# A change to a kernel

A Trainium2 kernel in raw Bass. Each change is traced through the code before it is run; then its result is given, and at the end why.

## The inputs

The reference program's inputs, by name, type and shape:

~~~text
L0_attn_x: float32 [4, 2048, 256]
L0_attn_rkv_w: float32 [1536, 256]
L0_attn_out_w: float32 [256, 512]
L0_attn_time_decay: float32 [256]
L0_attn_time_first: float32 [256]
L0_attn_time_decay_rev: float32 [256]
L0_attn_time_first_rev: float32 [256]
L0_ffn_gate_w: float32 [32, 256]
L0_ffn_gate_b: float32 [32]
L0_ffn_w1: float32 [32, 257, 1024]
L0_ffn_w2: float32 [32, 1025, 256]
L1_attn_wq: float32 [256, 256]
L1_attn_wk: float32 [256, 256]
L1_attn_wv: float32 [256, 256]
L1_ffn_router_prob: float32 [4, 512, 4]
L1_ffn_norm_w: float32 [256]
L1_ffn_norm_b: float32 [256]
L1_ffn_q_w: float32 [256, 256]
L1_ffn_q_b: float32 [256]
L1_ffn_k_w: float32 [256, 256]
L1_ffn_k_b: float32 [256]
L1_ffn_v_w: float32 [256, 256]
L1_ffn_v_b: float32 [256]
L1_ffn_o_w: float32 [256, 256]
L1_ffn_o_b: float32 [256]
~~~

## The kernel

This version passes the check below. Parts that the changes do not touch are left out, as marked.

~~~python
from contextlib import ExitStack
import concourse.bass as bass
from concourse import mybir
F32 = mybir.dt.float32
F32R = mybir.dt.float32r
ALU = mybir.AluOpType
ACT = mybir.ActivationFunctionType
AX_X = mybir.AxisListType.X
P = 128
B, T, D = 4, 2048, 256
TOK = B * T
GT = 512
J = GT // P
# ... lines 14 to 16 left out
def wait(eng, sem, value, step=None):
    if isinstance(value, int):
        if value > 0:
            eng.wait_ge(sem, value)
        return
    eng.wait_ge(sem, value)
    if step is not None:
        eng.sem_inc(step, 1)
# ... lines 25 to 37 left out
    def __init__(self, eng, sem, per_round, step=None):
        self.eng, self.sem, self.per, self.step = eng, sem, per_round, step
# ... lines 40 to 48 left out
    def link(self, ins, apart=False):
# ... lines 50 to 60 left out
    def sb(self, name, shape, dt=F32):
        return self.ctx.enter_context(self.nc.sbuf_tensor(f"{self.tag}_{name}", shape, dt))
    def ps(self, name, shape, dt=F32):
        return self.ctx.enter_context(self.nc.psum_tensor(f"{self.tag}_{name}", shape, dt))
    def sem(self, name):
        self.sems.append(self.nc.alloc_semaphore(name=f"{self.tag}_{name}"))
        return self.sems[-1]
def group(v, g):
    if isinstance(g, int):
        return v[g]
    n = len(v.shape)
    axes = " ".join("abcdef"[:n - 1])
    return v[bass.ds(g, 1)].rearrange(f"o {axes} -> (o a) {' '.join('abcdef'[1:n - 1])}")
def tokens(ap):
    return ap.rearrange("(g j p) n -> g p j n", j=J, p=P)
# ... lines 76 to 80 left out
        ins = nc.vector.bn_stats(stats[:, j, :], src[:, j, :])
    ch.link(ins, apart=True)
    for j in range(J):
        ins = nc.vector.bn_aggr(mv[:, j, :], stats[:, j, :])
# ... lines 85 to 88 left out
def ln_apply(nc, src, mv, rstd, dst):
    for j in range(J):
        ins = nc.vector.tensor_scalar(dst[:, j, :], src[:, j, :], mv[:, j, 0:1], rstd[:, j:j + 1],
                                      ALU.subtract, ALU.mult)
    return ins
def phase_norm_x(nc, x_v, ident_d, xnT_d):
    NX = 4
    with ExitStack() as ctx:
        m = Mem(nc, ctx, "nx")
        X = [m.sb(f"X{u}", [P, J, D]) for u in range(NX)]
# ... lines 99 to 103 left out
        RS = [m.sb(f"RS{u}", [P, J]) for u in range(2)]
# ... lines 105 to 108 left out
        const_ld, half_set, stat, var, eps, rs, xn_done, turned, xt = (m.sem(n) for n in (
            "const_ld", "half_set", "stat", "var", "eps", "rs", "xn_done", "turned", "xt"))
# ... lines 111 to 113 left out
        def _(sp):
            for g in range(NG):
                wait(sp, xn_done, g - NX + 1)
                sp.dma_start(X[g % NX][:, :, :], group(x_v, g)).then_inc(x_ld[g % NX], 16)
# ... lines 118 to 120 left out
        def _(pool):
            nc.gpsimd.memset(nhalf[:, :], -0.5).then_inc(half_set, 1)
            pool.wait_ge(half_set, 1)
            for g in range(NG):
                wait(pool, var, g + 1)
                nc.gpsimd.tensor_scalar(VE[g % 2][:, :], MV[g % 2][:, :, 1], EPS, None, ALU.add).then_inc(eps, 1)
                wait(pool, eps, g + 1)
                wait(pool, xn_done, g - 1)
                nc.gpsimd.tensor_tensor(RS[g % 2][:, :], VE[g % 2][:, :], nhalf[:, :], ALU.pow).then_inc(rs, 1)
# ... lines 130 to 142 left out
        def _(act):
            for g in range(NG):
# ... lines 145 to 149 left out
                act.dma_start(group(out_v, g), XT[u][:, :, :]).then_inc(t_st[u], 16)
# ... lines 151 to 153 left out
        def _(dve):
            def stats(g):
                wait(dve, x_ld[g % NX], 16 * (g // NX + 1))
                for j in range(J):
                    ins = nc.vector.bn_stats(ST[g % 2][:, j, :], X[g % NX][:, j, :])
                ins.then_inc(stat, 1)
                wait(dve, stat, g + 1)
                for j in range(J):
                    ins = nc.vector.bn_aggr(MV[g % 2][:, j, :], ST[g % 2][:, j, :])
                ins.then_inc(var, 1)
            def normed(g):
                wait(dve, rs, g + 1)
                wait(dve, turned, g - 1)
                for j in range(J):
                    ins = nc.vector.tensor_scalar(XN[g % 2][:, j, :], X[g % NX][:, j, :], MV[g % 2][:, j, 0:1],
                                                  RS[g % 2][:, j:j + 1], ALU.subtract, ALU.mult)
# ... lines 170 to 196 left out
def phase_attention(nc, tag, H, DH, scale, qk_d, v_d, out_d, ident_d, units=None):
# ... lines 198 to 269 left out
    with ExitStack() as ctx:
# ... lines 271 to 347 left out
        def _(sp):
# ... lines 349 to 360 left out
            def load(it, s):
# ... lines 362 to 364 left out
                for h in HALVES:
                    for k, part in enumerate((0, 0, 1)):
                        if it > 0:
                            sp.dma_start(QT[u][h + k * DH:h + (k + 1) * DH, :].bitcast(F32),
                                         group(qk_d[0, part], it)).then_inc(loaded[u], 16)
                    for k, part in enumerate((0, 1, 0)):
                        sp.dma_start(KT[u][h + k * DH:h + (k + 1) * DH, :].bitcast(F32),
                                     group(qk_d[1, part], it)).then_inc(loaded[u], 16)
                sp.dma_start(VS[u][:, :, :], group(v_d, it)).then_inc(loaded[u], 16)
# ... lines 374 to 380 left out
            def store(it, s):
                wait(sp, norm_done, it + 1, sp_step)
                if TWO:
                    sp.dma_start(out_d[it // H][:, :, it % H * DH:(it % H + 1) * DH], O[s % 2][:, :, :]).then_inc(ostored[s % 2], 16)
                    return
                for c, (bh, e) in enumerate(units[it]):
                    sp.dma_start(out_d[bh][:, e * W:(e + 1) * W],
                                 O[s % 2][c * DH:(c + 1) * DH, :]).then_inc(ostored[s % 2], 16)
# ... lines 389 to 405 left out
            def window(n, s):
# ... lines 407 to 410 left out
                if not isinstance(n, int) or n > 0:
                    store(n - 1, s + NBUF - 1)
# ... lines 413 to 415 left out
            store(N - 1, N - 1)
# ... lines 417 to 419 left out
        def _(pool):
# ... lines 421 to 432 left out
            def normalise_turned(it, s):
# ... lines 434 to 437 left out
                nc.gpsimd.tensor_tensor(out, fo[:, :, :, 0:DH],
                                        REC[s % 2][:, :, :].to_broadcast([P, W // P, NCH, DH]),
                                        ALU.mult).then_inc(norm_done, 1)
# ... lines 441 to 572 left out
        def _(act):
            if TWO:
                for h in HALVES:
                    for k, part in enumerate((0, 0, 1)):
                        act.dma_start(QT[0][h + k * DH:h + (k + 1) * DH, :].bitcast(F32),
                                      group(qk_d[0, part], 0)).then_inc(loaded[0], 16)
# ... lines 579 to 581 left out
            def exps(it, s, t):
# ... lines 583 to 588 left out
                nc.scalar.activation(PB[:, t % NPB, :], SP_[r][:, :],
                                     ACT.Exp, scale=scale).then_inc(exp_done, 1)
# ... lines 591 to 603 left out
            def put_sums(it):
# ... lines 605 to 608 left out
                nc.scalar.activation(L[:, :], LS[:, :], ACT.Exp, scale=-1.0).then_inc(rec_done, 1)
# ... lines 610 to 631 left out
        def _(dve):
# ... lines 633 to 649 left out
            def normalise(it, s):
# ... lines 651 to 653 left out
                nc.vector.tensor_tensor(O[s % 2][:, :], L[:, :], AVS[s % 2][:, :],
                                        ALU.mult).then_inc(norm_done, 1)
# ... lines 656 to 680 left out
def phase_wkv(nc, xnT_d, wT_d, decay_d, first_d, ident_d, ycat_d):
# ... lines 682 to 687 left out
    with ExitStack() as ctx:
# ... lines 689 to 703 left out
        pv, carry, num_done, den_done, d_done, n2_done, er_min, ln_r, ln_d, s_done, n_put, g_done, y_done = (
            m.sem(n) for n in ("pv", "carry", "num_done", "den_done", "d_done", "n2_done", "er_min", "ln_r", "ln_d",
                               "s_done", "n_put", "g_done", "y_done"))
# ... lines 707 to 724 left out
        def _(sp):
# ... lines 726 to 731 left out
            def store(b, n):
                dr, h, c = UNITS[n]
                wait(sp, y_done, NU * b + n + 1)
                sp.dma_start(y_v[b][dr * CC + h, :, span(dr, c):span(dr, c) + TC],
                             Y[n % 2][:, :]).then_inc(stored[n % 2], 16)
            load(0)
            for b in range(B):
                for n in range(NU):
# ... lines 740 to 742 left out
                    store(b, n)
# ... lines 744 to 746 left out
        def _(pe):
# ... lines 748 to 763 left out
            def numerator(b, n):
                g, s = NU * b + n, n % 2
                wait(pe, y_done, g)
# ... lines 767 to 781 left out
        def _(act):
# ... lines 783 to 786 left out
            def weights(b, n):
# ... lines 788 to 794 left out
                nc.scalar.activation(timed(ER[s][:, :], dr), PQ[2][:, :], ACT.Exp, scale=-1.0).then_inc(r_got, 1)
                wait(act, dd, g + 1)
                nc.scalar.activation(E1S[s][:, :], DL[s][:, :], ACT.Relu).then_inc(relu, 1)
                nc.scalar.activation(E2S[s][:, :], DL[s][:, :], ACT.Relu, scale=-1.0).then_inc(relu, 1)
                nc.scalar.activation(RHO[s][:, :], DL[s][:, :], ACT.Relu, bias=cz[:, j:j + 1],
                                     scale=-1.0).then_inc(relu, 1)
                wait(act, relu, 3 * g + 1)
                nc.scalar.activation(E1S[s][:, :], E1S[s][:, :], ACT.Exp, scale=-1.0).then_inc(ex, 1)
                wait(act, relu, 3 * g + 2)
                nc.scalar.activation(E2S[s][:, :], E2S[s][:, :], ACT.Exp, scale=-1.0).then_inc(ex, 1)
                wait(act, relu, 3 * g + 3)
                nc.scalar.activation(RHO[s][:, :], RHO[s][:, :], ACT.Exp, bias=cap[:, 0:1],
                                     scale=-1.0).then_inc(ex, 1)
            def gain(b, n):
                g, s = NU * b + n, n % 2
                wait(act, er_min, g + 1)
                nc.scalar.activation(ER[s][:, :], ER[s][:, :], ACT.Ln, bias=one[:, 0:1]).then_inc(ln_r, 1)
                wait(act, d_done, g + 1)
                nc.scalar.activation(PD[s][:, :], PD[s][:, :], ACT.Ln).then_inc(ln_d, 1)
                wait(act, y_done, g - 1)
                wait(act, s_done, g + 1)
                nc.scalar.activation(G[s][:, :], PD[s][:, :], ACT.Exp, scale=-1.0).then_inc(g_done, 1)
# ... lines 817 to 823 left out
        def _(pool):
            for g in range(B * NU):
# ... lines 826 to 830 left out
                nc.gpsimd.tensor_tensor(EV[s][:, :], E2S[s][:, :], V[s][:, :], ALU.mult).then_inc(pv, 1)
# ... lines 832 to 834 left out
                nc.gpsimd.tensor_tensor(T2[s][:, :], RHO[s][:, :], V[s][:, :], ALU.mult).then_inc(pv, 1)
        @block.vector
        def _(dve):
            dve.wait_ge(const_ld, 64)
            dve.wait_ge(w_exp, 1)
            nc.vector.tensor_scalar(w[:, :], w[:, :], -1.0, None, ALU.mult).then_inc(w_ready, 1)
            dve.wait_ge(w_ready, 1)
            nc.vector.scalar_tensor_tensor(out=cz[:, :], in0=w[:, :], scalar=-1.0, in1=u_[:, :], op0=ALU.mult,
# ... lines 843 to 857 left out
            def alpha(b, n):
# ... lines 859 to 863 left out
                nc.vector.tensor_tensor_scan(MN[s][:, 1:TC + 1], w[:, j:j + 1].to_broadcast([P, TC]),
# ... lines 865 to 873 left out
            def sums(b, n):
# ... lines 875 to 877 left out
                nc.vector.tensor_tensor_scan(DEN[s][:, 1:TC + 1], E1S[s][:, :], E2S[s][:, :], DEN[s][:, 0:1],
                                             ALU.mult, ALU.add).then_inc(den_done, 1)
# ... lines 880 to 884 left out
                nc.vector.tensor_tensor_scan(NUM[s][:, 1:TC + 1], E1S[s][:, :], EV[s][:, :], NUM[s][:, 0:1],
                                             ALU.mult, ALU.add).then_inc(num_done, 1)
# ... lines 887 to 899 left out
            def result(b, n):
                dr, h, c = UNITS[n]
                s, g = n % 2, NU * b + n
                wait(dve, n_put, g + 1)
                wait(dve, n2_done, g + 1)
                wait(dve, g_done, g + 1)
                wait(dve, stored[s], 8 * NU * b + 16 * (n // 2))
                nc.vector.tensor_tensor(timed(Y[s][:, :], dr), NP[:, :], G[s][:, :], ALU.mult).then_inc(y_done, 1)
            for b in range(B):
                for n in range(NU):
                    alpha(b, n)
                    if back(b, n, 2):
                        result(*back(b, n, 2))
# ... lines 913 to 918 left out
            result(B - 1, NU - 2)
# ... lines 920 to 922 left out
            result(*last)
# ... lines 924 to 926 left out
def phase_gate(nc, y_d, ow_d, x_d, xnew_d, rows, lg, ident_d, gw_d, gb_d):
    E4 = T // GT
    NGR = B * E4
    NX, NC = 3, 2 * CC
    tag = "r2"
    with ExitStack() as ctx:
        m = Mem(nc, ctx, tag)
        A = [m.sb(f"A{u}", [P, NC, GT]) for u in range(2)]
        X = [m.sb(f"X{u}", [P, J, D]) for u in range(NX)]
        XT = [m.sb(f"XT{u}", [P, CC, GT]) for u in range(2)]
        OW, OC = (m.sb(q, [P, NC, D]) for q in ("OW", "OC"))
# ... lines 938 to 944 left out
        GB = m.sb("GB", [B * EXPERTS, 1])
        PA = [m.ps(f"PA{u}", [P, J, D]) for u in range(2)]
        PT = m.ps("PT", [P, CC, GT])
        PG = m.ps("PG", [B * EXPERTS, GT])
        const_ld, ow_ld, half_set, o_stat, o_var, o_cent, a_done, stat0, stat1, var0, var1, eps0, eps1, rs0, rs1 = (
            m.sem(n) for n in ("const_ld", "ow_ld", "half_set", "o_stat", "o_var", "o_cent", "a_done", "stat0",
# ... lines 951 to 959 left out
        def _(sp):
            def load_a(g):
                wait(sp, a_done, g - 1)
                sp.dma_start(A[g % 2][:, :, :], group(y_d.rearrange("q p (g t) -> g p q t", t=GT), g))\
                    .then_inc(a_ld[g % 2], 16)
            def load_x(g):
# ... lines 966 to 968 left out
                sp.dma_start(X[u][:, :, :], group(tokens(x_d), g)).then_inc(x_ld[u], 16)
            def store(g):
                wait(sp, x_sum, g + 1)
                sp.dma_start(group(held(xnew_d), g), X[g % NX][:, :, :]).then_inc(x_st[g % NX], 16)
            sp.dma_start(OW[:, :, :], ow_d.rearrange("(q p) n -> p q n", p=P)).then_inc(ow_ld, 16)
# ... lines 974 to 981 left out
            for g in range(NGR):
# ... lines 983 to 985 left out
                store(g)
# ... lines 987 to 989 left out
        def _(pool):
            nc.gpsimd.memset(nhalf[:, :], -0.5).then_inc(half_set, 1)
            pool.wait_ge(half_set, 1)
# ... lines 993 to 1008 left out
        def _(pe):
            def source(g):
# ... lines 1011 to 1013 left out
                for j in range(J):
                    for q in range(NC):
                        ins = nc.tensor.matmul(PA[u][:, j, :], A[u][:, q, j * P:(j + 1) * P], OC[:, q, :],
                                               start=(q == 0), stop=(q == NC - 1))
                ins.then_inc(a_done, 1)
# ... lines 1019 to 1047 left out
        def _(act):
# ... lines 1049 to 1056 left out
            def take_logits(g):
                es = experts_of(g)
                wait(act, gated, g + 1)
                nc.scalar.activation(lg[es, g % E4 * GT:(g % E4 + 1) * GT], PG[es, :], ACT.Identity,
                                     bias=GB[es, 0:1]).then_inc(logits, 1)
# ... lines 1062 to 1068 left out
        def _(dve):
            def stats_a(g):
                wait(dve, a_done, g + 1)
                for j in range(J):
                    ins = nc.vector.bn_stats(ST0[:, j, :], PA[g % 2][:, j, :])
# ... lines 1074 to 1078 left out
            def add(g):
# ... lines 1080 to 1082 left out
                for j in range(J):
                    ins = nc.vector.scalar_tensor_tensor(out=X[u][:, j, :], in0=PA[g % 2][:, j, :],
                                                         scalar=RS0[:, j:j + 1], in1=X[u][:, j, :],
                                                         op0=ALU.mult, op1=ALU.add)
                ins.then_inc(x_sum, 1)
            def stats_x(g):
                wait(dve, x_sum, g + 1)
                for j in range(J):
                    ins = nc.vector.bn_stats(ST1[:, j, :], X[g % NX][:, j, :])
# ... lines 1092 to 1096 left out
            def normed(g):
                wait(dve, rs1, g + 1)
                for j in range(J):
                    ins = nc.vector.tensor_scalar(rows[:, g, j, :], X[g % NX][:, j, :], MV1[:, j, 0:1],
                                                  RS1[:, j:j + 1], ALU.subtract, ALU.mult)
                ins.then_inc(xn_done, 1)
            dve.wait_ge(ow_ld, 16)
            for q in range(NC):
                ins = nc.vector.bn_stats(OST[:, q, :], OW[:, q, :])
# ... lines 1106 to 1111 left out
            for q in range(NC):
                ins = nc.vector.tensor_scalar(OC[:, q, :], OW[:, q, :], OMV[:, q, 0:1], None, ALU.subtract)
# ... lines 1114 to 1121 left out
def phase_sliced(nc, ao_d, x_d, xnew_d, scales, ident_d, w_d, bias_d, nw_d, nb_d, qk_d, v_d):
    E4 = T // GT
    NGR = B * E4
    H, DH = HEADS2, DH2
    NX = 3
    tag = "r6"
    with ExitStack() as ctx:
        m = Mem(nc, ctx, tag)
        A = [m.sb(f"A{u}", [P, J, D]) for u in range(NX)]
        X = [m.sb(f"X{u}", [P, J, D]) for u in range(NX)]
# ... lines 1132 to 1141 left out
        NW, NB = (m.sb(q, [P, CC]) for q in ("NW", "NB"))
# ... lines 1143 to 1145 left out
        BCE = m.sb("BCE", [P, E4, 2 * CC])
# ... lines 1147 to 1153 left out
        const_ld, half_set, stat0, stat1, var0, var1, eps0, eps1, rs0, rs1 = (m.sem(n) for n in (
            "const_ld", "half_set", "stat0", "stat1", "var0", "var1", "eps0", "eps1", "rs0", "rs1"))
# ... lines 1156 to 1169 left out
        def _(sp):
            def load(g):
# ... lines 1172 to 1177 left out
                sp.dma_start(X[u][:, :, :], group(held(x_d), g)).then_inc(x_ld[u], 16)
            def store(g):
                u = g % 2
                wait(sp, xs_done, g + 1)
                sp.dma_start(group(held(xnew_d), g), XS[u][:, :, :]).then_inc(xs_st[u], 16)
            def store_qkv(g):
# ... lines 1184 to 1186 left out
                for a in range(2):
                    cs, k = (CC, P) if a else (len(rows(e)), rows(e)[0])
                    wait(sp, lo_done, so_far(g, CC * a + cs - 1))
                    for part, tile in enumerate((HI, LO)):
                        out = qk[a, part].rearrange("(c p) t -> p c t", p=P)
                        sp.dma_start(out[0:k, 0:cs, e * GT:(e + 1) * GT],
                                     tile[u][0:k, CC * a:CC * a + cs, :].bitcast(F32)).then_inc(l_st[u], 16)
# ... lines 1194 to 1199 left out
            with nc.allow_non_contiguous_dma(reason="columns of features"):
                sp.dma_start(BC[:, :], bias_d[0:2].rearrange("a (c p) -> p (a c)", p=P)).then_inc(const_ld, 16)
                sp.dma_start(NW[:, :], nw_d.rearrange("(c p) -> p c", p=P)).then_inc(const_ld, 16)
                sp.dma_start(NB[:, :], nb_d.rearrange("(c p) -> p c", p=P)).then_inc(const_ld, 16)
            sp.dma_start(BV[:, :], bias_d[2].partition_broadcast(P)).then_inc(const_ld, 16)
            load(1)
            for g in range(NGR):
                if g + 2 < NGR:
                    load(g + 2)
                store(g)
# ... lines 1210 to 1216 left out
        def _(pool):
            nc.gpsimd.memset(nhalf[:, :, :], -0.5).then_inc(half_set, 1)
            pool.wait_ge(half_set, 1)
# ... lines 1220 to 1224 left out
            def scale1(g):
                wait(pool, var1, g + 1)
                nc.gpsimd.tensor_scalar(VE1[:, 0, :], MV1[:, :, 1], 1.0 + EPS, EPS * EPS, ALU.mult,
# ... lines 1228 to 1237 left out
        def _(pe):
            pe.wait_ge(const_ld, 16 * 6)
            pe.wait_ge(nb_wide, CC)
            for e in range(E4):
                ks = rows(e)
                for q in range(2 * CC):
                    for c, k in enumerate(ks):
                        nc.tensor.matmul(PO[0][:, 0, e * 2 * CC + q:e * 2 * CC + q + 1],
                                         WQ[0:k, c, q * P:(q + 1) * P], NB[0:k, c:c + 1],
# ... lines 1247 to 1284 left out
        def _(act):
            def shifted(g):
# ... lines 1287 to 1290 left out
                for j in range(J):
                    ins = nc.scalar.activation(XS[u][:, j, :], X[g % NX][:, j, :], ACT.Identity,
                                               bias=NB0[u][:, j:j + 1])
# ... lines 1294 to 1298 left out
            def high(g):
                e, u = g % E4, g % 2
                wait(act, l_st[u], 80 * (g // 2))
                for a in range(2):
                    wait(act, proj, 2 * g + a + 1)
                    for c in range(CC if a else len(rows(e))):
                        q = a * CC + c
                        nc.scalar.activation(HI[u][:, q, :], PO[a][:, c, :], ACT.Identity,
                                             bias=BCE[:, e, q:q + 1]).then_inc(hi_done, 1)
# ... lines 1308 to 1313 left out
        def _(dve):
# ... lines 1315 to 1323 left out
            def add(g):
# ... lines 1325 to 1327 left out
                for j in range(J):
                    ins = nc.vector.scalar_tensor_tensor(out=X[u][:, j, :], in0=A[u][:, j, :], scalar=RS0[:, j:j + 1],
                                                         in1=X[u][:, j, :], op0=ALU.mult, op1=ALU.add)
                ins.then_inc(x_sum, 1)
                wait(dve, xs_done, g - 1)
                nc.vector.scalar_tensor_tensor(out=NB0[g % 2][:, :], in0=MV0[:, :, 0], scalar=-1.0, in1=RS0[:, :],
                                               op0=ALU.mult, op1=ALU.mult).then_inc(nb0_done, 1)
            def stats_x(g):
                wait(dve, x_sum, g + 1)
                for j in range(J):
                    ins = nc.vector.bn_stats(ST1[:, j, :], X[g % NX][:, j, :])
# ... lines 1339 to 1343 left out
            def inner(g):
# ... lines 1345 to 1347 left out
                for j in range(J):
                    ins = nc.vector.tensor_scalar(XI[u][:, j, :], X[g % NX][:, j, :], MV1[:, j, 0:1],
                                                  scales[:, g, 0, j:j + 1], ALU.subtract, ALU.mult)
# ... lines 1351 to 1360 left out
            def values(g):
                e, u = g % E4, g % 2
                wait(dve, vproj, g + 1)
                bv = BVE[:, e, :].rearrange("p (h d) -> p h d", d=DH).unsqueeze(2).to_broadcast([P, H, J, DH])
# ... lines 1365 to 1368 left out
            for c in range(CC):
                nc.vector.tensor_copy(NBB[:, c, :], NB[:, c:c + 1].to_broadcast([P, P])).then_inc(nb_wide, 1)
            for c in range(CC):
                nc.vector.tensor_scalar(WS[:, c, :], WQ[:, c, :], NW[:, c:c + 1], None, ALU.mult).then_inc(w_scaled, 1)
            for g in range(NGR):
# ... lines 1374 to 1378 left out
                if g == 0:
                    dve.wait_ge(b_put, 1)
                    nc.vector.tensor_tensor(BCE[:, :, :],
                                            PO[0][:, 0, 0:E4 * 2 * CC].rearrange("p (e q) -> p e q", q=2 * CC),
                                            BC[:, :].unsqueeze(1).to_broadcast([P, E4, 2 * CC]),
                                            ALU.add).then_inc(b_done, 1)
                    nc.vector.tensor_tensor(BVE[:, :, :], PV[:, :, :],
                                            BV[:, :].unsqueeze(1).to_broadcast([P, E4, D]), ALU.add).then_inc(b_done, 1)
# ... lines 1387 to 1392 left out
def phase_rope(nc, routed_d, eo_d, x_d, xnew_d, ident_d, w_d, rope_d, qk_d, v_d):
    E4 = T // GT
    NGR = B * E4
    H, DH = HEADS1, DH1
    VW = 32
    NX = 3
    NBK = T // P
    tag = "r4"
    with ExitStack() as ctx:
        m = Mem(nc, ctx, tag)
        A = [m.sb(f"A{u}", [EXPERTS, GT]) for u in range(NX)]
        X = [m.sb(f"X{u}", [P, J, D]) for u in range(NX)]
        XT = [m.sb(f"XT{u}", [P, CC, GT]) for u in range(2)]
        O, OC = (m.sb(q, [EXPERTS, B, D]) for q in ("O", "OC"))
# ... lines 1407 to 1424 left out
        PA = m.ps("PA", [P, J, D])
# ... lines 1426 to 1429 left out
        const_ld, w_ld, o_ld, half_set, mean_set, vb_set, o_stat, o_var, o_cent, w_mean, w_cent, tables = (
            m.sem(n) for n in ("const_ld", "w_ld", "o_ld", "half_set", "mean_set", "vb_set", "o_stat", "o_var",
                               "o_cent", "w_mean", "w_cent", "tables"))
        a_done, stat0, stat1, var0, var1, eps0, eps1, rs0, rs1, x_sum, turned, xt, half_turned = (m.sem(n) for n in (
            "a_done", "stat0", "stat1", "var0", "var1", "eps0", "eps1", "rs0", "rs1", "x_sum", "turned", "xt",
# ... lines 1435 to 1441 left out
        def _(sp):
            def load(g):
                b, e = divmod(g, E4)
                u = g % NX
                wait(sp, a_done, g - NX + 1)
# ... lines 1447 to 1450 left out
                sp.dma_start(X[u][:, :, :], group(held(x_d), g)).then_inc(x_ld[u], 16)
            def store(g):
                wait(sp, x_sum, g + 1)
                sp.dma_start(group(held(xnew_d), g), X[g % NX][:, :, :]).then_inc(x_st[g % NX], 16)
# ... lines 1455 to 1473 left out
            for g in range(NGR):
                if g + 2 < NGR:
                    load(g + 2)
                store(g)
# ... lines 1478 to 1486 left out
        def _(pool):
            nc.gpsimd.memset(nhalf[:, :], -0.5).then_inc(half_set, 1)
# ... lines 1489 to 1496 left out
            pool.wait_ge(half_set, 1)
# ... lines 1498 to 1534 left out
        def _(pe):
            def source(g):
# ... lines 1537 to 1539 left out
                for j in range(J):
                    ins = nc.tensor.matmul(PA[:, j, :], A[u][:, j * P:(j + 1) * P], OC[:, g // E4, :],
                                           start=True, stop=True)
                ins.then_inc(a_done, 1)
            def turn(g):
                wait(pe, x_sum, g + 1)
                for c in range(CC):
                    wait(pe, xt, CC * (g - 1) + c + 1)
                    for j in range(J):
                        ins = nc.tensor.transpose(PT[:, c, j * P:(j + 1) * P],
                                                  X[g % NX][:, j, c * P:(c + 1) * P], ident[:, :])
# ... lines 1551 to 1606 left out
        def _(act):
# ... lines 1608 to 1619 left out
            def values(g, q):
# ... lines 1621 to 1624 left out
                for jj in range(2):
                    j = 2 * q + jj
                    ins = nc.scalar.activation(VB[u][:, :, j, 0:DH], PV[:, jj, :].rearrange("p (h d) -> p h d", d=DH),
                                               ACT.Identity, scale=RS1[u][:, j:j + 1])
# ... lines 1629 to 1643 left out
        def _(dve):
            def stats_a(g):
                wait(dve, a_done, g + 1)
                for j in range(J):
                    ins = nc.vector.bn_stats(ST0[:, j, :], PA[:, j, :])
# ... lines 1649 to 1653 left out
            def add(g):
# ... lines 1655 to 1657 left out
                for j in range(J):
                    ins = nc.vector.scalar_tensor_tensor(out=X[u][:, j, :], in0=PA[:, j, :], scalar=RS0[:, j:j + 1],
                                                         in1=X[u][:, j, :], op0=ALU.mult, op1=ALU.add)
                ins.then_inc(x_sum, 1)
            def stats_x(g):
                wait(dve, x_sum, g + 1)
                for j in range(J):
                    ins = nc.vector.bn_stats(ST1[:, j, :], X[g % NX][:, j, :])
# ... lines 1666 to 1670 left out
            def rope(g, j):
# ... lines 1672 to 1674 left out
                cos, sin = (t[:, blk, :, :].unsqueeze(1).to_broadcast([P, 2 * H, DH // 2, 2]) for t in (COS, SIN))
                wait(dve, proj, n + 1)
                wait(dve, rs1, g + 1)
                nc.vector.scalar_tensor_tensor(out=ts, in0=qk[:, :, :, ::-1], scalar=RS1[u][:, j:j + 1], in1=sin,
                                               op0=ALU.mult, op1=ALU.mult).then_inc(crossed, 1)
                wait(dve, crossed, n + 1)
                nc.vector.scalar_tensor_tensor(out=qk, in0=qk, scalar=RS1[u][:, j:j + 1], in1=cos,
                                               op0=ALU.mult, op1=ALU.mult).then_inc(direct, 1)
# ... lines 1683 to 1708 left out
            for r in range(2):
                nc.vector.tensor_copy(COS[:, :, :, r], ROPE[:, :, 0, 1, :]).then_inc(tables, 1)
                nc.vector.tensor_scalar(SIN[:, :, :, r], ROPE[:, :, 1, 1, :], 2.0 * r - 1.0, None,
                                        ALU.mult).then_inc(tables, 1)
# ... lines 1713 to 1723 left out
def phase_experts(nc, rows, LG, w1_d, w2_d, pick_d, ident_d, w_d, o_d):
    HID = 1024
    NB, HC = T // P, HID // P
# ... lines 1727 to 1730 left out
    with ExitStack() as ctx:
# ... lines 1732 to 1735 left out
        WTS = m.sb("WTS", [P, NB, BE])
# ... lines 1737 to 1761 left out
        merged, ms_done, ms_turned, mts_done, me_done, pk_done, h_put, h_got, t_put, t_got, o_put, o_got, o_st = (
            m.sem(n) for n in ("merged", "ms_done", "ms_turned", "mts_done", "me_done", "pk_done", "h_put", "h_got",
                               "t_put", "t_got", "o_put", "o_got", "o_st"))
# ... lines 1765 to 1769 left out
        def _(sp):
# ... lines 1771 to 1793 left out
            for k in range(4):
                sp.dma_start(o_d.rearrange("b (g k) d -> k b g d", k=4)[k],
                             OS[32 * k:32 * k + B, :, :]).then_inc(o_st, 16)
            sp.wait_ge(w_st, 16)
            sp.wait_ge(o_st, 64)
# ... lines 1799 to 1807 left out
        def _(dve):
# ... lines 1809 to 1812 left out
            nc.vector.tensor_scalar(LG[:, :], LG[:, :], rtotal[:, 0:1], None, ALU.mult).then_inc(soft, 1)
# ... lines 1814 to 1819 left out
            for n in range(NB // HC):
# ... lines 1821 to 1839 left out
                if g == 0:
                    dve.wait_ge(zeroed, 6)
                nc.vector.tensor_copy(HT[:, :, :, 0:B], TP[:, :, :].rearrange("p c (k x) -> p c k x", k=4)
                                      [:, :, :, 0:B]).then_inc(t_got, 1)
            def result(g):
                wait(dve, o_put, g + 1)
                nc.vector.tensor_copy(OS[:, g, :], PO[:, 0:D]).then_inc(o_got, 1)
            operands(0)
            operands(1)
            for g in range(EG):
                hidden_turned(g)
                if g + 2 < EG:
                    operands(g + 2)
                result(g)
        @block.scalar
        def _(act):
            act.wait_ge(nmax_done, 1)
            nc.scalar.activation(LG[:, :], LG[:, :], ACT.Exp, bias=nmax[:, 0:1],
                                 accum_out=total[:, 0:1]).then_inc(exp_done, 1)
            for g in range(EG):
                wait(act, h_put, g + 1)
                wait(act, t_put, g)
                nc.scalar.activation(HS[:, :], PH[g % 2][:, :], ACT.Gelu).then_inc(h_got, 1)
        @block.tensor
        def _(pe):
            pe.wait_ge(const_ld, 64)
            pe.wait_ge(w_done, 1)
            for n in range(NB // HC):
                wait(pe, wt_got, n)
                for c in range(HC):
                    t = n * HC + c
                    ins = nc.tensor.transpose(TP[:, c, :], LG[:, t * P:(t + 1) * P], ident[:, :])
                ins.then_inc(wt_put, 1)
            pe.wait_ge(wt_got, NB // HC)
            for t in range(NB):
                for b in range(B):
                    ins = nc.tensor.matmul(PM[b * NE:(b + 1) * NE, 0:D], WTS[:, t, b * NE:(b + 1) * NE],
                                           rows[:, b * E4 + t // J, t % J, :], start=(t == 0), stop=(t == NB - 1))
            ins.then_inc(merged, 1)
            pe.wait_ge(ms_done, 1)
            for c in range(CC):
                ins = nc.tensor.transpose(TP[:, c, :], MS[:, c * P:(c + 1) * P], ident[:, :])
            ins.then_inc(ms_turned, 1)
            def hidden(g):
                u = g % 2
                wait(pe, me_done, g + 1)
                wait(pe, pk_done, g + 1)
                wait(pe, h_got, g - 1)
                wait(pe, w1_ld[u], 64 * (g // 2 + 1))
                for nh in range(HID // 512):
                    n = slice(nh * 512, (nh + 1) * 512)
                    for c in range(CC + 1):
                        for k in range(4):
                            lhsT, rhs = (ME[u][:, c, k, :], W1[u][:, k, c, n]) if c < CC else (PK[g % 3][:, k, :], B1[:, n])
                            ins = nc.tensor.matmul(PH[u][32 * k:32 * k + 32, n], lhsT, rhs,
                                                   start=(c == 0), stop=(c == CC))
                ins.then_inc(h_put, 1)
            def turn(g):
                wait(pe, h_got, g + 1)
                wait(pe, t_got, g)
                for c in range(HC):
                    ins = nc.tensor.transpose(TP[:, c, :], HS[:, c * P:(c + 1) * P], ident[:, :])
                ins.then_inc(t_put, 1)
            def out(g):
                u = g % 2
                wait(pe, t_got, g + 1)
                wait(pe, o_got, g)
                wait(pe, w2_ld[u], 64 * (g // 2 + 1))
                for c in range(HC + 1):
                    for k in range(4):
                        lhsT, rhs = (HT[:, c, k, :], W2[u][:, k, c, :]) if c < HC else (PK[g % 3][:, k, :], B2[:, :])
                        ins = nc.tensor.matmul(PO[32 * k:32 * k + 32, 0:D], lhsT, rhs,
                                               start=(c == 0), stop=(c == HC))
                ins.then_inc(o_put, 1)
            hidden(0)
            for g in range(EG):
                if g + 1 < EG:
                    hidden(g + 1)
                turn(g)
                out(g)
# ... lines 1920 to 1947 stand in the diff
        @block.sync
        def _(sp):
            def load_a(g):
                b, e = divmod(g, E4)
                ab = ao_d.rearrange("(b c h) d t -> b (h d) c t", b=B, c=CC)[b]
                cs = chunks(e)
                k = cs[0][1]
                wait(sp, a_done, g - 2)
                sp.dma_start(AT[g % 3][0:k, 0:len(cs), :],
                             ab[0:k, 0:len(cs), e * GT:(e + 1) * GT]).then_inc(a_ld[g % 3], 16)
            def load_x(g):
                wait(sp, y_done, g - NX + 1)
# ... lines 1960 to 1976 stand in the diff
                wait(pool, var, g + 1)
                nc.gpsimd.tensor_scalar(VE[g % 2][:, :], MV[g % 2][:, :, 1], EPS, None, ALU.add).then_inc(eps, 1)
                wait(pool, eps, g + 1)
                wait(pool, nb_done, g - 1)
                nc.gpsimd.tensor_tensor(RS[g % 2][:, :], VE[g % 2][:, :], nhalf[:, :], ALU.pow).then_inc(rs, 1)
# ... lines 1982 to 1987 stand in the diff
                wait(pe, z_done, g - 1)
                for j in range(J):
# ... lines 1990 to 1996 stand in the diff
            def rest(g):
                e, u = g % E4, g % 2
                if e == 0:
                    return
                wait(act, x_ld[g % NX], 16 * (g // NX + 1))
                wait(act, xo_done, g - NZ + 1)
                for j in range(J):
                    ins = nc.scalar.activation(Z[g % NZ][:, j, D >> e:D], X[g % NX][:, j, D >> e:D], ACT.Identity,
                                               scale=scales[:, g, 1, j:j + 1])
                ins.then_inc(rest_done, 1)
            rest(1)
            for g in range(NGR):
# ... lines 2009 to 2034 stand in the diff
                    ins = nc.vector.scalar_tensor_tensor(out=Z[g % NZ][:, j, 0:mm], in0=X[g % NX][:, j, 0:mm],
                                                         scalar=scales[:, g, 1, j:j + 1], in1=PA[u][:, j, 0:mm],
                                                         op0=ALU.mult, op1=ALU.add)
                ins.then_inc(z_done, 1)
            def stats(g):
                wait(dve, z_done, g + 1)
                wait(dve, rest_done, g - g // E4)
                for j in range(J):
                    ins = nc.vector.bn_stats(ST[g % 2][:, j, :], Z[g % NZ][:, j, :])
                ins.then_inc(stat, 1)
                wait(dve, stat, g + 1)
# ... lines 2046 to 2069 stand in the diff
    xnT = dram("xnT", [CC, P, TOK])
    ycat = dram("ycat", [2 * CC, P, TOK])
    x1, x2, x3 = (dram(n, [TOK, D]) for n in ("x1", "x2", "x3"))
    routed = dram("routed", [B, EXPERTS, T])
    expert_out = dram("expert_out", [B, EXPERTS, D])
    qk1 = dram("qk1", [2, 2, B * HEADS1, DH1, T])
    v1 = dram("v1", [B * HEADS1, P, T // P, 32])
    ao1 = dram("ao1", [B, P, T // P, D])
    qk2 = dram("qk2", [2, 2, B * HEADS2, DH2, T])
    v2 = dram("v2", [B * HEADS2, P, T // P, 32])
    ao2 = dram("ao2", [B * HEADS2, DH2, T])
    ident = d["ident"]
    with nc.sbuf_tensor("scales", [P, NG, 2, J], F32) as scales:
        phase_norm_x(nc, tokens(d["x"]), ident, xnT)
        phase_wkv(nc, xnT, d["rkv_w"], d["decay"], d["first"], ident, ycat)
        with nc.sbuf_tensor("rows", [P, NG, J, D], F32) as rows, nc.sbuf_tensor("lg", [B * EXPERTS, T], F32) as lg:
            phase_gate(nc, ycat, d["out_w"], d["x"], x1, rows, lg, ident, d["gate_w"], d["gate_b"])
            phase_experts(nc, rows, lg, d["w1"], d["w2"], d["pick"], ident, routed, expert_out)
        phase_rope(nc, routed, expert_out, x1, x2, ident, d["wqkv1"], d["rope"], qk1, v1)
        phase_attention(nc, "at1", HEADS1, DH1, DH1 ** -0.5, qk1, v1, ao1, ident)
        phase_sliced(nc, ao1, x2, x3, scales, ident, d["wqkv2"], d["bias2"], d["norm_w"], d["norm_b"], qk2, v2)
        phase_attention(nc, "at2", HEADS2, DH2, D ** -0.5, qk2, v2, ao2, ident, units=sliced_units())
        phase_final(nc, ao2, d["o_w"], d["o_b"], scales, x3, out_d)
def kernel(**inputs):
    import numpy as _np
    import concourse.bacc as _bacc
    from concourse.bass_utils import run_bass_kernel_spmd as _run
    a = {k: _np.asarray(v) for k, v in inputs.items()}
    def columns(name):
        return _np.stack([a[name], a[name + "_rev"]]).reshape(2 * CC, P).T
    def selector(dh):
        width = 32 if dh + 1 <= 32 else 64
        return (_np.arange(P)[:, None] % width == _np.arange(dh + 1)[None, :]).astype(_np.float32)
    freq = (1.0 / 10000.0 ** (_np.arange(0, DH1, 2, dtype=_np.float32) / DH1)).astype(_np.float32)
    angle = _np.outer(_np.arange(T, dtype=_np.float32), freq)
    rope = _np.stack([_np.cos(angle), _np.sin(angle)], 1)
    rope = _np.stack([rope * DH1 ** -0.5, rope], 2).reshape(T // P, P, 2, 2, DH1 // 2)
    arrays = {
        "x": a["L0_attn_x"].reshape(TOK, D),
        "rkv_w": a["L0_attn_rkv_w"].T,
        "decay": columns("L0_attn_time_decay"),
        "first": columns("L0_attn_time_first"),
        "out_w": a["L0_attn_out_w"].T,
        "gate_w": a["L0_ffn_gate_w"].T,
        "gate_b": a["L0_ffn_gate_b"].reshape(EXPERTS, 1),
        "w1": a["L0_ffn_w1"],
        "w2": a["L0_ffn_w2"],
        "wqkv1": _np.concatenate([a["L1_attn_wq"].T, a["L1_attn_wk"].T, a["L1_attn_wv"].T], 1),
        "wqkv2": _np.concatenate([a["L1_ffn_q_w"].T, a["L1_ffn_k_w"].T, a["L1_ffn_v_w"].T], 1),
        "bias2": _np.stack([a["L1_ffn_q_b"], a["L1_ffn_k_b"], a["L1_ffn_v_b"]]),
        "norm_w": a["L1_ffn_norm_w"],
        "norm_b": a["L1_ffn_norm_b"],
        "o_w": a["L1_ffn_o_w"].T,
        "o_b": a["L1_ffn_o_b"],
        "ident": _np.eye(P, dtype=_np.float32),
        "pick": _np.repeat(_np.eye(EXPERTS, dtype=_np.float32)[:, :, None], B, axis=2),
        "rope": rope.transpose(1, 0, 2, 3, 4).astype(_np.float32),
        "sel1": selector(DH1),
        "sel2": selector(DH2),
    }
    nc = _bacc.Bacc("TRN2", target_bir_lowering=False, num_devices=1)
    feed, views = {}, {}
    for name, v in arrays.items():
        feed[f"in_{name}"] = _np.ascontiguousarray(v)
        views[name] = nc.dram_tensor(f"in_{name}", v.shape, F32, kind="ExternalInput").ap()
    out_d = nc.dram_tensor("out_0", (TOK, D), F32, kind="ExternalOutput").ap()
    sandwich(nc, views, out_d)
    result = _run(nc, [feed], core_ids=[0]).results[0]["out_0"]
    return result.reshape(B, T, D)
~~~

## The check

Each version is built for the chip and then run in the instruction-level simulator with its race detector on. The run must end, and the outputs must be finite and agree with the reference within bounds. A version can fail by a data race, a semaphore race, a deadlock, NaN or inf, wrong values, a read of memory that it has not written, or a refusal by the build. The simulator fills memory that was never written with NaN and refuses most reads of bytes that still belong to an earlier tile.

## Change 1, to the kernel above

~~~diff
--- before.py
+++ after.py
@@ -1920,28 +1920,29 @@
 def phase_final(nc, ao_d, ow_d, ob_d, scales, x_d, out_d):
     E4 = T // GT
     NGR = B * E4
-    NX, NZ = 4, 3
+    NX, NZ, NO = 4, 3, 3
     tag = "fin"
     with ExitStack() as ctx:
         m = Mem(nc, ctx, tag)
         AT = [m.sb(f"AT{u}", [P, CC, GT]) for u in range(3)]
         X = [m.sb(f"X{u}", [P, J, D]) for u in range(NX)]
         Z = [m.sb(f"Z{u}", [P, J, D]) for u in range(NZ)]
-        XO = [m.sb(f"XO{u}", [P, J, D]) for u in range(2)]
+        XO = [m.sb(f"XO{u}", [P, J, D]) for u in range(NO)]
         OW = m.sb("OW", [P, CC, D])
-        OB = m.sb("OB", [P, D])
+        OB = m.sb("OB", [1, D])
+        ONE = m.sb("ONE", [1, P])
         ST = [m.sb(f"ST{u}", [P, J, 6]) for u in range(2)]
         MV = [m.sb(f"MV{u}", [P, J, 2]) for u in range(2)]
         VE = [m.sb(f"VE{u}", [P, J]) for u in range(2)]
         nhalf = m.sb("nhalf", [P, J])
         RS, NB = ([m.sb(f"{q}{u}", [P, J]) for u in range(2)] for q in ("RS", "NB"))
         PA = [m.ps(f"PA{u}", [P, J, D]) for u in range(2)]
-        ow_ld, ob_ld, half_set, a_done, biased, z_done, rest_done, stat, var, eps, rs, y_done, nb_done, xo_done = (
-            m.sem(n) for n in ("ow_ld", "ob_ld", "half_set", "a_done", "biased", "z_done", "rest_done", "stat", "var",
+        ow_ld, ob_ld, half_set, one_set, a_done, z_done, rest_done, stat, var, eps, rs, y_done, nb_done, xo_done = (
+            m.sem(n) for n in ("ow_ld", "ob_ld", "half_set", "one_set", "a_done", "z_done", "rest_done", "stat", "var",
                                "eps", "rs", "y_done", "nb_done", "xo_done"))
         x_ld = [m.sem(f"x_ld{u}") for u in range(NX)]
         a_ld = [m.sem(f"a_ld{u}") for u in range(3)]
-        o_st = [m.sem(f"o_st{u}") for u in range(2)]
+        o_st = [m.sem(f"o_st{u}") for u in range(NO)]
         block = ctx.enter_context(nc.Block())
         def chunks(e):
             return [(c, min(P, (D >> e) - c * P)) for c in range(CC) if (D >> e) > c * P]
@@ -1960,17 +1961,27 @@
                 sp.dma_start(X[g % NX][:, :, :], group(held(x_d), g)).then_inc(x_ld[g % NX], 16)
             sp.dma_start(OW[:, :, :], ow_d.rearrange("(c p) n -> p c n", p=P)).then_inc(ow_ld, 16)
             load_a(0)
-            sp.dma_start(OB[:, :], ob_d.partition_broadcast(P)).then_inc(ob_ld, 16)
+            sp.dma_start(OB[:, :], ob_d.partition_broadcast(1)).then_inc(ob_ld, 16)
             load_x(0)
             load_a(1)
             load_x(1)
             load_x(2)
+            def store(g):
+                wait(sp, y_done, g + 1)
+                sp.dma_start(group(tokens(out_d), g), XO[g % NO][:, :, :]).then_inc(o_st[g % NO], 16)
             for g in range(2, NGR):
                 load_a(g)
                 if g + 1 < NGR:
                     load_x(g + 1)
+                if g > 2:
+                    store(g - 3)
+            for g in range(NGR - 3, NGR):
+                store(g)
+            for u in range(NO):
+                sp.wait_ge(o_st[u], 16 * len(range(u, NGR, NO)))
         @block.gpsimd
         def _(pool):
+            nc.gpsimd.memset(ONE[:, :], 1.0).then_inc(one_set, 1)
             nc.gpsimd.memset(nhalf[:, :], -0.5).then_inc(half_set, 1)
             pool.wait_ge(half_set, 1)
             for g in range(NGR):
@@ -1982,6 +1993,8 @@
         @block.tensor
         def _(pe):
             pe.wait_ge(ow_ld, 16)
+            pe.wait_ge(ob_ld, 16)
+            pe.wait_ge(one_set, 1)
             for g in range(NGR):
                 e, u = g % E4, g % 2
                 wait(pe, a_ld[g % 3], 16 * (g // 3 + 1))
@@ -1990,7 +2003,8 @@
                     cs = chunks(e)
                     for c, k in cs:
                         ins = nc.tensor.matmul(PA[u][:, j, 0:D >> e], AT[g % 3][0:k, c, j * P:(j + 1) * P],
-                                               OW[0:k, c, 0:D >> e], start=(c == 0), stop=(c == len(cs) - 1))
+                                               OW[0:k, c, 0:D >> e], start=(c == 0), stop=False)
+                    ins = nc.tensor.matmul(PA[u][:, j, 0:D >> e], ONE[:, :], OB[:, 0:D >> e], start=False, stop=True)
                 ins.then_inc(a_done, 1)
         @block.scalar
         def _(act):
@@ -2009,26 +2023,17 @@
                 u = g % 2
                 if g + 2 < NGR:
                     rest(g + 2)
-                wait(act, y_done, g + 1)
                 wait(act, nb_done, g + 1)
-                wait(act, o_st[u], 16 * (g // 2))
-                for j in range(J):
-                    ins = nc.scalar.activation(XO[u][:, j, :], Z[g % NZ][:, j, :], ACT.Identity, bias=NB[u][:, j:j + 1])
+                wait(act, o_st[g % NO], 16 * (g // NO))
+                for j in range(J):
+                    ins = nc.scalar.activation(XO[g % NO][:, j, :], Z[g % NZ][:, j, :], ACT.Identity,
+                                               bias=NB[u][:, j:j + 1], scale=RS[u][:, j:j + 1])
                 ins.then_inc(xo_done, 1)
-                wait(act, xo_done, g + 1)
-                act.dma_start(group(tokens(out_d), g), XO[u][:, :, :]).then_inc(o_st[u], 16)
-            for u in range(2):
-                act.wait_ge(o_st[u], 8 * NGR)
         @block.vector
         def _(dve):
             def add(g):
                 u, mm = g % 2, D >> g % E4
-                if g == 0:
-                    dve.wait_ge(ob_ld, 16)
                 wait(dve, a_done, g + 1)
-                nc.vector.tensor_tensor(PA[u][:, :, 0:mm], PA[u][:, :, 0:mm],
-                                        OB[:, 0:mm].unsqueeze(1).to_broadcast([P, J, mm]), ALU.add).then_inc(biased, 1)
-                wait(dve, biased, g + 1)
                 wait(dve, x_ld[g % NX], 16 * (g // NX + 1))
                 wait(dve, xo_done, g - NZ + 1)
                 for j in range(J):
@@ -2046,24 +2051,26 @@
                 for j in range(J):
                     ins = nc.vector.bn_aggr(MV[g % 2][:, j, :], ST[g % 2][:, j, :])
                 ins.then_inc(var, 1)
-            def result(g):
+            def shift(g):
                 u = g % 2
                 wait(dve, rs, g + 1)
                 wait(dve, xo_done, g - 1)
                 nc.vector.scalar_tensor_tensor(out=NB[u][:, :], in0=MV[u][:, :, 0], scalar=-1.0, in1=RS[u][:, :],
                                                op0=ALU.mult, op1=ALU.mult).then_inc(nb_done, 1)
-                wait(dve, stat, g + 1)
-                for j in range(J):
-                    ins = nc.vector.scalar_tensor_tensor(out=Z[g % NZ][:, j, :], in0=Z[g % NZ][:, j, :], scalar=RS[u][:, j:j + 1],
-                                                         in1=X[g % NX][:, j, :], op0=ALU.mult, op1=ALU.add)
-                ins.then_inc(y_done, 1)
+            def result(g):
+                wait(dve, xo_done, g + 1)
+                nc.vector.tensor_tensor(XO[g % NO][:, :, :], XO[g % NO][:, :, :], X[g % NX][:, :, :],
+                                        ALU.add).then_inc(y_done, 1)
             add(0)
             stats(0)
             for g in range(NGR):
                 if g + 1 < NGR:
                     add(g + 1)
                     stats(g + 1)
-                result(g)
+                shift(g)
+                if g > 0:
+                    result(g - 1)
+            result(NGR - 1)
 def sandwich(nc, d, out_d):
     def dram(name, shape):
         return nc.dram_tensor(name, shape, F32, kind="Internal").ap()
~~~

### Trace

**Step 1. The hunks in order.**
- Setup: `XO` grows from 2 to 3 buffers and `o_st` to 3 semaphores. `OB` shrinks to `[1, D]`, and `ONE` `[1, P]` is new. `biased` goes and `one_set` comes.
- sync: `OB` is loaded to one partition. The stores move here from scalar, lagging the loads by three groups, with a final wait on each `o_st`.
- gpsimd: a memset of `ONE`.
- tensor: waits on `ob_ld` and `one_set`. Each j gets one extra K=1 matmul into `PA[u]`.
- scalar: the activation into `XO[g % NO]` now takes `scale=RS[u]`. It no longer waits on `y_done`.
- vector: the bias add on PSUM goes. `result` splits into `shift(g)` (writes `NB`) and `result(g)` (adds `X` to `XO`), with `result` one trip late.

**Step 2. Is the bias matmul legal and initialised?** `ONE[:, :]` is the stationary operand, [1,128]; `OB[:, 0:D >> e]` is the moving operand, [1, 256 or fewer]. The output is [128, D>>e], and both operands start at partition 0. `ONE` is covered by `pe.wait_ge(one_set, 1)` and `OB` by `pe.wait_ge(ob_ld, 16)`. The one-partition broadcast fills the whole of `OB`.

The first matmul of each j has `start=(c == 0)`, and the bias matmul follows in order with `start=False`. `PA[u]` is [P, 4, 256], so a bank of 2 KiB holds two j. Group j+1's start clears bits in the same bank, but group j is already complete and its data stay. The sum therefore holds AT·OW plus the bias, and `a_done` sits on the last j's bias matmul; matmuls complete in program order per the Trainium skill's TensorE page.

**Step 3. Does any removed wait leave PSUM open?** The vector engine now reads `PA[u]` only in `add(g)`, after `wait(dve, a_done, g + 1)`. The tensor engine rewrites `PA[u]` for g after `z_done >= g-1`, which is add(g-2). That is the last reader of the bank, so it closes.

**Step 4. XO slots.** For g=0, 1, 2 the wait `o_st[g % NO] >= 16*(g // NO)` is 0. For g=3 it is `o_st[0] >= 16`, met by store(0). store(0) waits `y_done >= 1`, so result(0) has written `XO[0]`. Only one store per slot is in flight, because store(3) needs result(3), which needs XO(3), which needs store(0). With NGR=16, slot 0 gets 6 stores and slots 1 and 2 get 5; `len(range(u, 16, 3))` gives 6, 5, 5. The loop stores 0 to 12 for g=3..15, then 13 to 15, with none missed or repeated.

**Step 5. Can it lock?** Trip g=3 on sync: load_a(3) needs `a_done >= 1`, load_x(4) needs `y_done >= 1`, then store(0) needs `y_done >= 1`. result(0) runs on the vector engine in trip 1, after add(2), stats(2) and shift(1). add(2) needs x_ld for group 2, already issued, and load_a(2), issued before any store. XO(0) needs `nb_done >= 1` from shift(0) in trip 0.

Middle trip: add(g+1) needs load_x(g+1), which waits `y_done >= g-2`, thus result(g-3), done in vector trip g-2. `xo_done >= g-1` for add(g+1) needs shift(g-2), also earlier. XO(g) needs store(g-3), which sync reaches once `y_done >= g-2`. The last trip, result(15), waits `xo_done >= 16` after shift(15). No cycle appears.

**Step 6. Z, X and NB.** `Z[g % 3]` is rewritten by add(g) and rest(g) after `xo_done >= g-2`, meaning XO(g-3) has read it. `X[g % 4]` is reloaded after `y_done >= g-3`, meaning result(g-4) has read it; earlier add and rest reads precede through `xo_done`. `NB[u]` is rewritten in shift(g) after `xo_done >= g-1`, which is XO(g-2), its last scalar reader. These three are guarded.

**Step 7. RS: a buffer with a new reader.** The scalar activation now reads `scale=RS[u][:, j:j + 1]`. RS has two slots. The writer is gpsimd: `wait(pool, nb_done, g - 1)` and then the pow into `RS[g % 2]`. Does anything hold the write for g until XO(g-2) has read the same slot?

Take g=2, slot 0. gpsimd passes `var >= 3`, `eps >= 3` and `nb_done >= 1`, then writes `RS[0]`. XO(0) itself waits for `nb_done >= 1`, so that increment releases both reader and writer. It can show only that shift(0) is done with `RS[0]`, not that the activation is.

**Step 8. Is there an indirect order through `var`?** `var >= 3` comes from stats(2), in vector trip 1. Before it the vector engine has run add(0), stats(0), add(1), stats(1), shift(0), then add(2), stats(2).
- Their `xo_done` waits are: add(2), `2 - 3 + 1 = 0`; shift(0), negative. Neither waits for XO(0).
- result(0), with `wait(dve, xo_done, 1)`, comes after shift(1), hence after stats(2).
- stats(2) waits `rest_done >= 2`. rest(2) is issued in scalar trip 0 before XO(0), so its completion says nothing of the four activations that follow it.
- The tensor side waits `z_done`, and the sync loads of group 2 have no wait on XO(0).

No chain leads from XO(0)'s end to the pow for g=2.

**Step 9. A middle trip, g=9.** The pow into `RS[1]` needs `var >= 10` and `nb_done >= 8`. Up to stats(9) the strongest vector waits are result(6) with `xo_done >= 7` and add(9) with `xo_done >= 7`. XO(7) would be `xo_done >= 8`, one short. load_x(9) waits `y_done >= 6`, weaker still. rest(9) is issued in scalar trip 7 before XO(7). The gap exists on every trip from g=2 to 15.

**Step 10. Did the replaced code cover it?** Formerly the RS readers were both on the vector engine inside result(g-2), issued before stats(g), whose `var` gpsimd awaited. The read moved to the scalar engine and the gpsimd wait stayed on `nb_done`. Moving the reader is what opens the pair.

**Step 11. Remaining places.** MV and ST are written and read by the vector engine with `stat` and `var` as before, and gpsimd's read of MV precedes `rs`. The arithmetic is Z·RS − mean·RS + X, the same result as before. SBUF growth is about 4 KiB for the third `XO` plus 512 bytes for `ONE`, with `OB` the same size per partition.

**Step 12. Weighing.** The values would likely be right in typical timing, since the vector engine has an add, statistics and (from the second trip) a result to run before `var` rises. Yet the scalar reads of `RS[g % 2]` and the gpsimd overwrite two groups later are unordered by any semaphore. The race detector should report that pair, first at group 2. Forecast: a data race on `RS`.

Verdict before the run: it fails with a data race (chance of passing: 9 in 100).

### Result

The version failed with a data race.

~~~text
RaceCondition: Single-core race (core 0)
WRITE(fin_RS0) without proper synchronization with prior op READ(fin_RS0) which is Activation instruction #6063, but this WRITE is only synchronized with Activation instructions through #6062.
Prior Instruction I-68226 : ACT Activation wait:S[fin_nb_done]>=1 out=[dt.float32@fin_XO0_set:[[1024, 128], [1, 256]]] in=[dt.float32@fin_Z0_set:[[1024, 128], [1, 256]], dt.float32@fin_NB0_set:[[4, 128], [1, 1]], dt.float32@fin_RS0_set:[[4, 128], [1, 1]], 0] func=ActivationFunctionType.Identity 
Current Instruction I-67968 :  PL TensorTensor wait:S[fin_nb_done]>=1 out=[dt.float32@fin_RS0_set:[[4, 128], [1, 4]]] in=[dt.float32@fin_VE0_set:[[4, 128], [1, 4]], dt.float32@fin_nhalf_set:[[4, 128], [1, 4]]] op=AluOpType.pow  update:S[fin_rs]++1
~~~

## Trying a fix

Step 7 found this: the pow on PL at group 2, held only by `fin_nb_done` >= 1, overwrites `fin_RS0` while Activation #6063 of group 0 may still read it. The wait must count `xo_done`, whose increment ends that reader.

~~~diff
--- before.py
+++ after.py
@@ -1989,5 +1989,5 @@
                 nc.gpsimd.tensor_scalar(VE[g % 2][:, :], MV[g % 2][:, :, 1], EPS, None, ALU.add).then_inc(eps, 1)
                 wait(pool, eps, g + 1)
-                wait(pool, nb_done, g - 1)
+                wait(pool, xo_done, g - 1)
                 nc.gpsimd.tensor_tensor(RS[g % 2][:, :], VE[g % 2][:, :], nhalf[:, :], ALU.pow).then_inc(rs, 1)
         @block.tensor
~~~

`xo_done` >= g - 1 means the activations of group g - 2 have ended. They waited for `nb_done` >= g - 1, so `shift(g - 2)` is ordered too. The new wait could lock only if group g - 2's activations needed `rs` of group g; they need `shift(g - 2)` and the store of group g - 5, both earlier. No space or count changes. A second fault hidden by the first remains the main risk, and a small one. Chance of passing: 93 in 100.

The patched version passed the check.

The pass bears out the repair in the simulator; the patched version was not run on a chip. The patch cures the fault: the pow for group g follows group g-2's last read of the slot. The try's "held only by" leaves out `var` >= 3 and `eps` >= 3, which also hold the pow but do not count that read. Its list of what the activations need is incomplete: `rest(g)`, queued ahead of those activations, needs `load_x(g)`, thus `result(g - 4)`, which is earlier too.

## Why change 1 failed

The deciding rule, from the Trainium skill's architecture overview, is that engines run in parallel and synchronise only through semaphores. A count that lets a reader start says nothing of its end.

Before the change the vector engine was the reader of `RS`. `result(g-2)` stood ahead of `stats(g)` in its queue, so `var >= g + 1` came after all its reads of the slot, of which `nb_done` counted only the first. Neither count includes the scalar engine's new read.

A chip is therefore exposed too: a delayed activation would take group 2's scale for group 0's rows. How often is not run.

The trace in hindsight. Steps 7 and 8 decided it, and the result confirms group 2 as the first pair. Recounted, step 9 holds: for g=9 the strongest wait is `xo_done >= 7`, while 8 is needed. The patched version keeps the bias matmul, the three `XO` slots and the late `result`, so its pass settles the doubts of steps 2 to 6 for the simulator only. Step 12's "The values would likely be right in typical timing" remains a guess, not run.

To carry over. When a read of a rotating buffer moves to another engine, check that a wait ahead of the slot's next write counts that reader's completion, or an increment ordered after it, and not only the increment that lets the reader start.
